# A change to a kernel

A Trainium2 kernel in Tile for eight cores. Each change is traced through the code before it is run; then its result is given, and at the end why.

## The inputs

From the reference program:

~~~python
kernel_name = 'mk_xattn_ffn_d1_seqx_r4_b64dce'
~~~

The reference program's inputs, by name, type and shape, before any split over the cores:

~~~text
x: bfloat16 [8, 512, 256]
ctx_1024: bfloat16 [8, 512, 256]
L0_xattn_Wq: bfloat16 [256, 256]
L0_xattn_bq: bfloat16 [256]
L0_xattn_Wk: bfloat16 [256, 256]
L0_xattn_bk: bfloat16 [256]
L0_xattn_Wv: bfloat16 [256, 256]
L0_xattn_bv: bfloat16 [256]
L0_xattn_Wo: bfloat16 [256, 256]
L0_xattn_bo: bfloat16 [256]
L0_ffn_W1: bfloat16 [8, 1024, 256]
L0_ffn_b1: bfloat16 [8, 1024]
L0_ffn_W2: bfloat16 [8, 256, 1024]
L0_ffn_b2: bfloat16 [8, 256]
~~~

## The kernel

This version passes the check below.

~~~python
from concourse import bass, mybir
from concourse.replica_groups import get_cc_xor_peer_info
BF = mybir.dt.bfloat16
F32 = mybir.dt.float32
I32 = mybir.dt.int32
ACTF = mybir.ActivationFunctionType
ALU = mybir.AluOpType
AX = mybir.AxisListType
ET = mybir.EngineType
NH, HD, S, D, DI = 16, 16, 512, 256, 1024
KT = 4
NC = 4
LN_EPS = 1e-5
HP = HD + 1
SAFE_SQ = (4.0 * 60.0) ** 2
IF_SLOT = 10
def input_shard_spec():
    cores = ("core_a", "core_b", "hbm")
    return {
        "x": (cores, None, None),
        "ctx_1024": (cores, None, None),
        "L0_ffn_W1": (cores, None, None),
        "L0_ffn_b1": (cores, None),
        "L0_ffn_W2": (cores, None, None),
        "L0_ffn_b2": (cores, None),
    }
def _unit_groups():
    return [list(range(u, min(u + 3, NC * NH))) for u in range(0, NC * NH, 3)]
def kernel(tc, ins, outs):
    nc = tc.nc
    out = outs[0]
    x_d, ctx_d = ins["x"], ins["ctx_1024"]
    wq_d, wk_d, wv_d, wo_d = (ins["L0_xattn_W" + k] for k in "qkvo")
    bq_d, bk_d, bv_d, bo_d = (ins["L0_xattn_b" + k] for k in "qkvo")
    w1_d, b1_d, w2_d, b2_d = (ins["L0_ffn_" + k] for k in ("W1", "b1", "W2", "b2"))
    PE, ACT, DVE, POOL, SP = ET.PE, ET.Activation, ET.DVE, ET.Pool, ET.SP
    with (
        tc.sbuf_pool(name="sb", bufs=1) as sb,
        tc.sbuf_pool(name="wk", bufs=2) as wk,
        tc.psum_pool(name="ps", bufs=1) as ps,
    ):
        recv = [sb.tile([128, 7, D], BF, name=f"recv{c}") for c in range(NC)]
        osb = [sb.tile([128, D], BF, name=f"osb{c}") for c in range(NC)]
        P = [ps.tile([128, 512], F32, name=f"p{k}", offset=2048 * k) for k in range(6)]
        pv = ps.tile([128, 512], F32, name="pv", offset=2048 * 6)
        m0 = ps.tile([128, 512], F32, name="m0", offset=2048 * 7)
        scB = ps.tile([128, 3, 512], F32, name="scB", offset=0)
        scA = ps.tile([128, 3, 512], F32, name="scA", offset=2048 * 3)
        sc = [scB, scA]
        def bf(t):
            return t.bitcast(BF)
        ctxn = sb.tile([128, KT, D], BF, name="ctxn")
        xn_nat = sb.tile([128, NC, D], BF, name="xn_nat")
        wqn = sb.tile([128, 2, D], BF, name="wqn")
        wkn = sb.tile([128, 2, D], BF, name="wkn")
        wvn = sb.tile([128, 2, D], BF, name="wvn")
        won = sb.tile([128, 2, D], BF, name="won")
        w1n = sb.tile([128, 8, D], BF, name="w1n")
        w2n = sb.tile([128, 2, DI], BF, name="w2n")
        brow = sb.tile([12, 128], BF, name="brow")
        b1r = sb.tile([128, DI], BF, name="b1r")
        bvr = sb.tile([128, D], BF, name="bvr")
        ident = sb.tile([128, 128], BF, name="ident")
        zer = sb.tile([128, 512], BF, name="zer")
        wkT = sb.tile([128, 2, NH, 32], BF, name="wkT")
        wqT = sb.tile([128, 2, NH, 32], BF, name="wqT")
        v_aug = sb.tile([128, KT, NH, HP], BF, name="v_aug")
        nhalf = sb.tile([128, NC], F32, name="nhalf")
        blk = sb.tile([128, 4], BF, name="blk")
        xv = x_d[0].rearrange("(p t) d -> p t d", t=NC)
        w3 = lambda w: w[:, :].rearrange("(o p) d -> p o d", p=128)
        browp = brow[:].rearrange("r (j e) -> r j e", e=32)
        nc.sync.dma_start(out=xn_nat[:, 0, :], in_=xv[:, 0, :])
        nc.scalar.dma_start(out=wkn[:], in_=w3(wk_d))
        nc.sync.dma_start(out=ctxn[:], in_=ctx_d[0].rearrange("(p t) d -> p t d", t=KT))
        nc.vector.memset(zer[:], 0.0)
        nc.vector.memset(brow[:], 0.0)
        nc.gpsimd.memset(ident[:], 0.0)
        nc.gpsimd.affine_select(
            out=ident[:], in_=ident[:], compare_op=ALU.not_equal, fill=1.0, base=0,
            pattern=[[-1, 128]], channel_multiplier=1,
        )
        nc.vector.memset(browp[0:4, :, HD : HD + 1], 1.0)
        nc.sync.dma_start(out=wqn[:], in_=w3(wq_d))
        nc.scalar.dma_start(out=browp[0:4, :, 0:HD], in_=bk_d[:].rearrange("(g j d) -> g j d", j=4, d=HD))
        nc.sync.dma_start(out=browp[4:8, :, 0:HD], in_=bq_d[:].rearrange("(g j d) -> g j d", j=4, d=HD))
        nc.vector.memset(wkT[:, 0, :, :], 0.0)
        nc.vector.memset(wkT[:, 1, :, :], 0.0)
        nc.vector.memset(wqT[:, 0, :, :], 0.0)
        nc.vector.memset(wqT[:, 1, :, :], 0.0)
        nc.gpsimd.memset(nhalf[:], -0.5)
        nc.sync.dma_start(out=wvn[:], in_=w3(wv_d))
        nc.sync.dma_start(out=xn_nat[:, 1:NC, :], in_=xv[:, 1:NC, :])
        nc.sync.dma_start(out=brow[8:10, :], in_=bo_d[:].rearrange("(k p) -> k p", p=128))
        nc.sync.dma_start(out=brow[10:12, :], in_=b2_d[0].rearrange("(k p) -> k p", p=128))
        nc.sync.dma_start(out=w2n[:], in_=w2_d[0].rearrange("(o p) d -> p o d", p=128))
        nc.sync.dma_start(out=won[:], in_=w3(wo_d))
        nc.sync.dma_start(out=w1n[:], in_=w1_d[0].rearrange("(k p) d -> p k d", p=128))
        nc.sync.dma_start(out=b1r[:], in_=b1_d[0:1, :].to_broadcast([128, DI]))
        nc.sync.dma_start(out=bvr[:], in_=bv_d[:].rearrange("(a d) -> a d", a=1).to_broadcast([128, D]))
        ctxT = sb.tile([128, 2, S], BF, name="ctxT")
        qT = sb.tile([128, NC, 4, 128], BF, name="qT")
        kT = sb.tile([128, 4, S], BF, name="kT")
        bcol = sb.tile([128, 12], F32, name="bcol")
        mv1 = sb.tile([128, NC, 2], F32, name="mv1")
        ve1 = sb.tile([128, NC], F32, name="ve1")
        rs1 = sb.tile([128, NC], F32, name="rs1")
        xln = sb.tile([128, NC, D], BF, name="xln")
        xT = sb.tile([128, NC, 2, 128], BF, name="xT")
        xbT = sb.tile([128, NC, 2, 128], BF, name="xbT")
        wvT = sb.tile([128, 2, D], BF, name="wvT")
        w2T = sb.tile([128, 8, D], BF, name="w2T")
        weff = sb.tile([128, 2, D], BF, name="weff")
        cen = sb.tile([128, 256], BF, name="cen")
        wg = sb.tile([128, 2, 512], BF, name="wg")
        ri = sb.tile([128, 2, 512], BF, name="ri")
        bop = sb.tile([128, 2], F32, name="bop")
        beffb = sb.tile([128, 4, 128], BF, name="beffb")
        beff = sb.tile([128, D], F32, name="beff")
        ksq = sb.tile([128, 4, S], BF, name="ksq")
        qsq = sb.tile([128, 4, S], BF, name="qsq")
        sq = sb.tile([128, 2, 128], BF, name="sq")
        pb1 = sb.tile([128, 2, DI], F32, name="pb1")
        pbv = sb.tile([128, 2, D], F32, name="pbv")
        bcs = sb.tile([128, 4], F32, name="bcs")
        bob = sb.tile([128, D], F32, name="bob")
        xb = sb.tile([128, NC - 1, D], F32, name="xb")
        def tr(dst, src):
            p = src.shape[0]
            nc.tensor.transpose(dst, src, ident[0:p, 0:p])
        def ln1_stats(c):
            st = wk.tile([128, 6], F32, name="st1")
            nc.vector.bn_stats(st[:], xn_nat[:, c, :])
            nc.vector.bn_aggr(mv1[:, c, :], st[:])
        def ln1_rstd(c0, c1):
            nc.vector.tensor_scalar(ve1[:, c0:c1], mv1[:, c0:c1, 1], LN_EPS, None, op0=ALU.add)
            nc.gpsimd.tensor_tensor(rs1[:, c0:c1], ve1[:, c0:c1], nhalf[:, c0:c1], op=ALU.pow)
        def ln1_apply(c, eng):
            eng.tensor_scalar(
                xln[:, c, :], xn_nat[:, c, :], mv1[:, c, 0:1], rs1[:, c : c + 1],
                op0=ALU.subtract, op1=ALU.mult,
            )
        def k_project(g, bank, act=False):
            for kb in range(2):
                nc.tensor.matmul(
                    bank, wkT[:, kb, 4 * g : 4 * g + 4, :].rearrange("p h d -> p (h d)"),
                    ctxT[:, kb, :], start=kb == 0, stop=kb == 1,
                )
            if act:
                nc.scalar.activation(kT[:, g, :], bank, ACTF.Identity, bias=bcol[:, g : g + 1])
            else:
                nc.vector.tensor_scalar(kT[:, g, :], bank, bcol[:, g : g + 1], None, op0=ALU.add)
        def q_mms(c, g, bank):
            for kb in range(2):
                nc.tensor.matmul(
                    bank[:, g * 128 : (g + 1) * 128],
                    wqT[:, kb, 4 * g : 4 * g + 4, :].rearrange("p h d -> p (h d)"),
                    xT[:, c, kb, :], start=kb == 0, stop=kb == 1,
                )
        def q_evac(c, g0, g1, bank):
            nc.vector.tensor_tensor(
                qT[:, c, g0:g1, :], bank[:, g0 * 128 : g1 * 128].rearrange("p (g t) -> p g t", t=128),
                bcol[:, 4 + g0 : 4 + g1].unsqueeze(2).to_broadcast([128, g1 - g0, 128]), op=ALU.add,
            )
        def q_project(c, bank):
            for g in range(4):
                q_mms(c, g, bank)
            q_evac(c, 0, 4, bank)
        groups = _unit_groups()
        NG = len(groups)
        exu = sb.tile([128, 45, 512], BF, name="exu")
        ex = [exu[:, gr[0] % 45 : gr[0] % 45 + len(gr), :] for gr in groups]
        def scores(i):
            for kt in range(KT):
                for s, u in enumerate(groups[i]):
                    c, h = divmod(u, NH)
                    g, j = divmod(h, 4)
                    r = slice(32 * j, 32 * j + HP)
                    nc.tensor.matmul(
                        sc[i % 2][:, s, kt * 128 : (kt + 1) * 128],
                        kT[r, g, kt * 128 : (kt + 1) * 128], qT[r, c, g, :],
                        start=True, stop=True,
                    )
        def expo(i):
            n = len(groups[i])
            nc.scalar.activation(ex[i], sc[i % 2][:, 0:n, :], ACTF.Exp, scale=0.25)
        group_of = {u: (i, s) for i, gr in enumerate(groups) for s, u in enumerate(gr)}
        cn = [sb.tile([128, NH, HD], BF, name=f"cn{c}") for c in range(NC)]
        pvb = [pv] * NC
        def pv_unit(u):
            c, h = divmod(u, NH)
            i, s = group_of[u]
            for kt in range(KT):
                nc.tensor.matmul(
                    pvb[c][:, h * HP : (h + 1) * HP],
                    ex[i][:, s, kt * 128 : (kt + 1) * 128], v_aug[:, kt, h, :],
                    start=kt == 0, stop=kt == KT - 1,
                )
        def norm(c, h0, h1):
            rc = wk.tile([128, NH], F32, name="rc")
            pvv = pvb[c][:, 0 : NH * HP].rearrange("p (h d) -> p h d", d=HP)
            nc.vector.reciprocal(rc[:, h0:h1], pvv[:, h0:h1, HD])
            nc.vector.tensor_tensor(
                cn[c][:, h0:h1, :], pvv[:, h0:h1, 0:HD],
                rc[:, h0:h1].unsqueeze(2).to_broadcast([128, h1 - h0, HD]), op=ALU.mult,
            )
        def warm(n, bank):
            for _ in range(n):
                nc.tensor.matmul(bank, zer[:, 0:128], zer[:], start=True, stop=True)
        man = tc.manual_schedule(engines={PE, ACT, DVE, POOL})
        man.__enter__()
        warm(6, P[3][:])
        ln1_stats(0)
        ln1_rstd(0, 1)
        ct = [bf(P[0][:])[:, 0:512], bf(P[1][:])[:, 0:512]]
        for kb in range(2):
            for t in range(KT):
                tr(ct[kb][:, t * 128 : (t + 1) * 128], ctxn[:, t, kb * 128 : (kb + 1) * 128])
            nc.scalar.copy(ctxT[:, kb, :], ct[kb])
        def w_tr(dst, wn, o):
            for kb in range(2):
                tr(dst[:, kb * 128 : (kb + 1) * 128], wn[:, o, kb * 128 : (kb + 1) * 128])
        def w_evac(dst, o, src):
            nc.vector.tensor_copy(
                dst[:, :, 8 * o : 8 * o + 8, 0:HD], src.rearrange("p (k h d) -> p k h d", k=2, d=HD)
            )
        ln1_apply(0, nc.vector)
        wk_ps, wq_ps = bf(P[2][:]), bf(pv[:])
        w_tr(wk_ps[:, 0:256], wkn, 0)
        w_evac(wkT, 0, wk_ps[:, 0:256])
        xt_ps = bf(m0[:])
        for kb in range(2):
            tr(xt_ps[:, kb * 128 : (kb + 1) * 128], xln[:, 0, kb * 128 : (kb + 1) * 128])
        nc.vector.tensor_copy(xT[:, 0, :, :], xt_ps[:, 0:256].rearrange("p (k t) -> p k t", k=2))
        w_tr(wq_ps[:, 0:256], wqn, 0)
        w_evac(wqT, 0, wq_ps[:, 0:256])
        b_ps = bf(P[2][:])[:, 0:8]
        tr(b_ps, brow[0:8, :])
        nc.scalar.copy(bcol[:, 0:8], b_ps)
        for half, bank in ((0, P[4]), (1, P[5])):
            for kb in range(2):
                nc.tensor.matmul(
                    bank[:, 0:256], wkT[:, kb, 0:4, :].rearrange("p h d -> p (h d)"),
                    ctxT[:, kb, half * 256 : (half + 1) * 256], start=kb == 0, stop=kb == 1,
                )
        q_mms(0, 0, m0[:])
        nc.scalar.activation(kT[:, 0, 0:256], P[4][:, 0:256], ACTF.Identity, bias=bcol[:, 0:1])
        q_evac(0, 0, 1, m0[:])
        nc.scalar.activation(kT[:, 0, 256:512], P[5][:, 0:256], ACTF.Identity, bias=bcol[:, 0:1])
        k_project(1, P[3][:], act=True)
        q_mms(0, 1, pv[:])
        q_evac(0, 1, 2, pv[:])
        p1 = bf(P[4][:])
        w_tr(p1[:, 0:256], wkn, 1)
        w_tr(p1[:, 256:512], wqn, 1)
        w_evac(wkT, 1, p1[:, 0:256])
        w_evac(wqT, 1, p1[:, 256:512])
        outv = out[:, :, :].rearrange("b (p t) d -> t p b d", t=NC)
        def gather(cc, c):
            for arm in tc.SwitchCoreId([ET.Pool, ET.SP]):
                rank = arm.logical % 8
                if rank == 0:
                    total = 0
                    for r in range(1, 8):
                        base = (arm.logical % 128) + r
                        total += get_cc_xor_peer_info(base, r, node_id_4=arm.node_id_4).peer_dma_mask.bit_count()
                    nc.sync.dma_start(out=outv[c, :, 0, :], in_=osb[c][:])
                    if c == 0:
                        cc.wait_entry_barrier(synchronizes=[r[:] for r in recv])
                    cc.wait_inc(cc.sems[c], total, acquire=[recv[c][:]])
                    nc.sync.dma_start(out=outv[c, :, 1:8, :], in_=recv[c][:])
                else:
                    peer = get_cc_xor_peer_info(arm.logical % 128, rank, node_id_4=arm.node_id_4)
                    cc.remote_dma(
                        recv[c][:, rank - 1, :], osb[c][:], remote_sem=cc.sems[c],
                        pid=peer.peer_pid, routing_id=peer.peer_routing_id,
                        dma_engine_mask=peer.peer_dma_mask,
                    )
        def j_fill(n):
            return lambda b: warm(n, b[:])
        def j_wv(b):
            p = bf(b[:])
            for kb in range(2):
                for o in range(2):
                    tr(p[:, kb * 256 + o * 128 : kb * 256 + (o + 1) * 128], wvn[:, o, kb * 128 : (kb + 1) * 128])
            nc.vector.tensor_copy(wvT[:], p[:, 0:512].rearrange("p (k d) -> p k d", k=2))
        def j_v(half):
            def f(b):
                for t2 in range(2):
                    t = half * 2 + t2
                    for kb in range(2):
                        nc.tensor.matmul(
                            b[:, t2 * 256 : (t2 + 1) * 256], ctxT[:, kb, t * 128 : (t + 1) * 128], wvT[:, kb, :],
                            start=kb == 0, stop=kb == 1,
                        )
                nc.vector.tensor_copy(
                    v_aug[:, half * 2 : half * 2 + 2, :, 0:HD],
                    b[:].rearrange("p (t h d) -> p t h d", t=2, d=HD),
                )
            return f
        def j_k(g):
            return lambda b: k_project(g, b[:])
        def j_q0(b):
            q_mms(0, 2, b[:])
            q_mms(0, 3, b[:])
            q_evac(0, 2, 4, b[:])
        def j_stats(c):
            return lambda b: ln1_stats(c)
        def j_rstd(c0, c1):
            return lambda b: ln1_rstd(c0, c1)
        def j_xt(c0, c1):
            def f(b):
                p = bf(b[:])
                for c in range(c0, c1):
                    ln1_apply(c, nc.vector)
                for c in range(c0, c1):
                    for kb in range(2):
                        k = (c - c0) * 2 + kb
                        tr(p[:, k * 128 : (k + 1) * 128], xln[:, c, kb * 128 : (kb + 1) * 128])
                nc.vector.tensor_copy(
                    xT[:, c0:c1, :, :],
                    p[:, 0 : (c1 - c0) * 256].rearrange("p (c k t) -> p c k t", c=c1 - c0, k=2),
                )
            return f
        def j_q(c):
            return lambda b: q_project(c, b[:])
        def j_w2(kh):
            def f(b):
                p = bf(b[:])
                for k in range(4):
                    for o in range(2):
                        kk = kh * 4 + k
                        tr(p[:, k * 256 + o * 128 : k * 256 + (o + 1) * 128], w2n[:, o, kk * 128 : (kk + 1) * 128])
                for k2 in range(2):
                    nc.vector.tensor_copy(
                        w2T[:, kh * 4 + 2 * k2 : kh * 4 + 2 * k2 + 2, :],
                        p[:, k2 * 512 : (k2 + 1) * 512].rearrange("p (k d) -> p k d", k=2),
                    )
            return f
        def j_weff(ib):
            def f(b):
                for k in range(8):
                    nc.tensor.matmul(
                        b[:, ib * 256 : (ib + 1) * 256], w1n[:, k, ib * 128 : (ib + 1) * 128],
                        w2T[:, k, :], start=k == 0, stop=k == 7,
                    )
                if ib == 1:
                    nc.vector.tensor_copy(weff[:], b[:].rearrange("p (k d) -> p k d", k=2))
            return f
        def j_wc(b):
            for ib in range(2):
                for kb in range(2):
                    nc.tensor.matmul(
                        b[:, ib * 256 : (ib + 1) * 256], cen[:, (kb != ib) * 128 : (kb != ib) * 128 + 128],
                        weff[:, kb, :], start=kb == 0, stop=kb == 1,
                    )
            nc.vector.tensor_copy(ri[:, :, 256:512], b[:].rearrange("p (k d) -> p k d", k=2))
        def j_wo(b):
            p = bf(b[:])
            for kb in range(2):
                for o in range(2):
                    tr(p[:, kb * 256 + o * 128 : kb * 256 + (o + 1) * 128], won[:, o, kb * 128 : (kb + 1) * 128])
            nc.vector.tensor_copy(wg[:, :, 0:256], p[:, 0:512].rearrange("p (k d) -> p k d", k=2))
        def j_g(b):
            for ib in range(2):
                for mk in range(2):
                    nc.tensor.matmul(
                        b[:, ib * 256 : (ib + 1) * 256], won[:, mk, ib * 128 : (ib + 1) * 128],
                        ri[:, mk, 256:512], start=mk == 0, stop=mk == 1,
                    )
            nc.vector.tensor_copy(wg[:, :, 256:512], b[:].rearrange("p (k d) -> p k d", k=2))
        def j_bias(b):
            for o in range(2):
                nc.gpsimd.tensor_tensor(pb1[:, o, :], w2n[:, o, :], b1r[:], op=ALU.mult)
                nc.gpsimd.tensor_tensor(pbv[:, o, :], won[:, o, :], bvr[:], op=ALU.mult)
        def j_bias2(b):
            nc.vector.tensor_reduce(bcs[:, 2:4], pb1[:], axis=AX.X, op=ALU.add)
            nc.vector.tensor_reduce(bcs[:, 0:2], pbv[:], axis=AX.X, op=ALU.add)
            nc.vector.tensor_tensor(bcs[:], bcs[:], bcol[:, 8:12], op=ALU.add)
            nc.vector.tensor_copy(bop[:], bcs[:, 0:2])
            nc.vector.tensor_copy(beffb[:], bcs[:].unsqueeze(2).to_broadcast([128, 4, 128]))
        def j_beff(b):
            for o in range(4):
                nc.tensor.matmul(b[:, o * 128 : (o + 1) * 128], beffb[:, o, :], ident[:], start=True, stop=True)
            nc.vector.tensor_copy(bob[:], b[:, 0:256])
            nc.vector.tensor_copy(beff[:], b[:, 256:512])
            nc.gpsimd.tensor_tensor(
                xb[:], xn_nat[:, 0 : NC - 1, :], bob[:].unsqueeze(1).to_broadcast([128, NC - 1, D]), op=ALU.add
            )
        def j_xbt(b):
            p = bf(b[:])
            for kb in range(2):
                for c in range(NC):
                    tr(p[:, (kb * NC + c) * 128 : (kb * NC + c + 1) * 128], xn_nat[:, c, kb * 128 : (kb + 1) * 128])
            for kb in range(2):
                nc.vector.tensor_scalar(
                    xbT[:, :, kb, :], p[:, kb * 512 : (kb + 1) * 512].rearrange("p (c t) -> p c t", c=NC),
                    bop[:, kb : kb + 1], None, op0=ALU.add,
                )
        flag = sb.tile([1, 1], I32, name="flag")
        nm = sb.tile([128, 2], BF, name="nm")
        def j_ksq(b):
            nc.gpsimd.tensor_tensor(ksq[:], kT[:], kT[:], op=ALU.mult)
        def j_qsq(c0, c1, eng):
            def f(b):
                q = qT[:, c0:c1].rearrange("p c g t -> p c (g t)")
                eng.tensor_tensor(qsq[:, c0:c1, :], q, q, op=ALU.mult)
            return f
        def j_mx(v, k):
            def f(b):
                mx = lambda o, a_, b_: nc.vector.tensor_tensor(o, a_, b_, op=ALU.max)
                mx(v[:, 0:2, :], v[:, 0:2, :], v[:, 2:4, :])
                mx(v[:, 0, :], v[:, 0, :], v[:, 1, :])
                mx(v[:, 0, 0:256], v[:, 0, 0:256], v[:, 0, 256:512])
                mx(sq[:, k, :], v[:, 0, 0:128], v[:, 0, 128:256])
            return f
        def j_bc(b):
            tr(bf(b[:])[:, 0:12], brow[:])
            nc.vector.tensor_copy(bcol[:, 8:12], bf(b[:])[:, 8:12])
        def j_n1(b):
            for a_ in range(2):
                nc.tensor.matmul(b[:, 4 * a_ : 4 * a_ + 4], sq[:, a_, :], blk[:], start=True, stop=True)
            nc.vector.tensor_reduce(
                nm[:], b[:, 0:8].rearrange("p (a n) -> p a n", a=2), axis=AX.X, op=ALU.max
            )
        def j_n2(b):
            p = bf(b[:])
            for a in range(2):
                tr(p[0:1, a * 128 : (a + 1) * 128], nm[:, a : a + 1])
            n2 = wk.tile([1, 2], F32, name="n2")
            nc.vector.tensor_reduce(
                n2[:], p[0:1, 0:256].rearrange("p (a n) -> p a n", a=2), axis=AX.X, op=ALU.max
            )
            nc.vector.tensor_scalar(
                flag[:], n2[:, 0:1], n2[:, 1:2], SAFE_SQ, op0=ALU.mult, op1=ALU.is_gt
            )
        def t_tr(c, kb, b):
            tr(b[:, kb * 128 : (kb + 1) * 128],
               cn[c][:, 8 * kb : 8 * kb + 8, :].rearrange("p h d -> p (h d)"))
        cT = [sb.tile([128, 2, 128], BF, name=f"cT{c}") for c in range(NC)]
        def j_t1(c):
            def f(b):
                for kb in range(2):
                    t_tr(c, kb, bf(b[:]))
                nc.vector.tensor_copy(cT[c][:], bf(b[:])[:, 0:256].rearrange("p (k t) -> p k t", k=2))
            return f
        def t_stats(c, x2):
            st = wk.tile([128, 6], F32, name="st2")
            mv = wk.tile([128, 2], F32, name="mv2")
            rs = wk.tile([128, 1], F32, name="rs2")
            ve = wk.tile([128, 1], F32, name="ve2")
            nc.vector.bn_stats(st[:], x2)
            nc.vector.bn_aggr(mv[:], st[:])
            nc.vector.tensor_scalar(ve[:], mv[:, 1:2], LN_EPS, None, op0=ALU.add)
            nc.gpsimd.tensor_tensor(rs[:], ve[:], nhalf[:, 0:1], op=ALU.pow)
            return rs
        def t_out(c, b, x2):
            rs = t_stats(c, x2)
            x2b = wk.tile([128, D], F32, name="x2b")
            nc.vector.tensor_tensor(x2b[:], x2, beff[:], op=ALU.add)
            nc.vector.scalar_tensor_tensor(
                osb[c][:], b[:, 256:512], rs[:, 0:1], x2b[:], op0=ALU.mult, op1=ALU.add
            )
        def j_t2(c, cc):
            def f(b):
                for kb in range(2):
                    nc.tensor.matmul(b[:], cT[c][:, kb, :], wg[:, kb, :], start=kb == 0, stop=False)
                for kb in range(2):
                    nc.tensor.matmul(
                        b[:, 256:512], xbT[:, c, kb, :], ri[:, kb, 256:512], start=False, stop=kb == 1
                    )
                x2 = wk.tile([128, D], F32, name="x2")
                nc.vector.tensor_tensor(x2[:], b[:, 0:256], xb[:, c, :], op=ALU.add)
                t_out(c, b, x2[:])
                gather(cc, c)
            return f
        def row_max_shift():
            nmx = wk.tile([128, NH], F32, name="nmx")
            neg = sb.tile([128, NH, 32], BF, name="neg")
            nc.vector.memset(neg[:], 0.0)
            qs = sb.tile([128, 4, 128], BF, name="qs")
            with tc.For_i(0, NC, 1) as c:
                qc = qT[:, bass.ds(c, 1), :, :].rearrange("p c g t -> p (c g) t")
                nc.vector.tensor_copy(qs[:], qc)
                for h in range(NH):
                    g, j = divmod(h, 4)
                    r = slice(32 * j, 32 * j + HD)
                    bank = scA[:, h % 3, :]
                    nc.tensor.matmul(bank, qs[r, g, :], kT[r, g, :], start=True, stop=True)
                    nc.vector.tensor_reduce(nmx[:, h : h + 1], bank, axis=AX.X, op=ALU.max)
                nc.vector.tensor_scalar(neg[:, :, HD], nmx[:], -1.0, None, op0=ALU.mult)
                p = bf(scB[:, 0, :])
                for g in range(4):
                    tr(p[:, g * 128 : (g + 1) * 128], neg[:, 4 * g : 4 * g + 4, :].rearrange("p h d -> p (h d)"))
                nc.vector.tensor_tensor(qc, qs[:], p[:, 0:512].rearrange("p (g t) -> p g t", g=4), op=ALU.add)
        def redo(i):
            exv = exu[:, 0 : 2 * NH, :].rearrange("p (c g j) (b k q) -> p c g j b k q", c=2, g=4, b=2, k=2)
            ks = sb.tile([128, S], BF, name="ks")
            qs2 = sb.tile([128, 2, 128], BF, name="qs2")
            with tc.For_i(0, 4, 1) as g:
                nc.vector.tensor_copy(ks[:], kT[:, bass.ds(g, 1), :].rearrange("p a s -> p (a s)"))
                nc.vector.tensor_copy(qs2[:], qT[:, 0:2, bass.ds(g, 1), :].rearrange("p c a t -> p c (a t)"))
                for j in range(4):
                    r = slice(32 * j, 32 * j + HP)
                    pair = sc[j % 2][:, 0:2, :].rearrange("p b (k c q) -> p b k c q", k=2, c=2)
                    for kt in range(KT):
                        nc.tensor.matmul(
                            pair[:, kt // 2, kt % 2, :, :], ks[r, kt * 128 : (kt + 1) * 128],
                            qs2[r, :, :], start=True, stop=True,
                        )
                    for c in range(2):
                        nc.scalar.activation(
                            exv[:, c, bass.ds(g, 1), j, :, :, :].rearrange("p a b k q -> p (a b) k q"),
                            pair[:, :, :, c, :], ACTF.Exp, scale=0.25,
                        )
            for k in range(i + 1):
                if groups[k][-1] >= 2 * NH:
                    scores(k)
                    expo(k)
            scores(i + 1)
        with tc.collective(
            replica_groups=[list(range(8))], shared_outs=[r[:] for r in recv], sems=NC
        ) as cc:
            nc.vector.memset(v_aug[:, :, :, HD], 1.0)
            nc.gpsimd.memset(blk[:], 0.0)
            for j in range(4):
                nc.gpsimd.memset(blk[32 * j : 32 * j + HD, j : j + 1], 1.0)
            nc.gpsimd.memset(ri[:, :, 0:256], 0.0)
            for kb in range(2):
                nc.gpsimd.tensor_copy(ri[:, kb, kb * 128 : (kb + 1) * 128], ident[:])
            nc.gpsimd.memset(cen[:], -1.0 / D)
            nc.gpsimd.tensor_tensor(cen[:, 0:128], cen[:, 0:128], ident[:], op=ALU.add)
            jobs = {
                0: [(j_k(2), m0), (j_q0, pv), (j_stats(1), m0), (j_rstd(1, 2), m0)],
                1: [(j_xt(1, 2), m0), (j_k(3), pv), (j_fill(1), m0)],
                2: [(j_q(1), m0), (j_stats(2), m0), (j_stats(3), m0), (j_rstd(2, 4), m0), (j_wv, pv), (j_fill(1), m0)],
                3: [(j_xt(2, 4), m0), (j_v(0), pv), (j_ksq, m0), (j_qsq(0, 2, nc.gpsimd), m0)],
                4: [(j_q(2), m0), (j_v(1), pv)],
                5: [(j_q(3), m0), (j_qsq(2, 4, nc.vector), m0), (j_fill(2), pv)],
                6: [(j_w2(0), m0), (j_mx(ksq, 0), m0), (j_fill(1), pv)],
                7: [(j_w2(1), m0), (j_mx(qsq, 1), m0), (j_n1, pv), (j_bias, pv), (j_fill(1), pv)],
                8: [(j_weff(0), m0), (j_n2, pv), (j_bc, pv)],
                9: [(j_weff(1), m0)],
                10: [(j_wc, m0)],
                11: [(j_wo, m0), (j_bias2, pv)],
                12: [(j_g, m0)],
                13: [(j_beff, m0)],
                14: [(j_xbt, m0)],
                15: [(j_t1(0), m0)],
                16: [(j_t2(0, cc), m0)],
                17: [(j_t1(1), m0)],
                18: [(j_t2(1, cc), m0)],
                19: [(j_t1(2), m0)],
                20: [(j_t2(2, cc), m0)],
            }
            fills = {10: 1, 11: 1}
            done = {"u": 0}
            def pv_step(limit, most):
                n = 0
                while done["u"] < limit and n < most:
                    u = done["u"]
                    pv_unit(u)
                    n += 1
                    done["u"] += 1
                    if u % NH == NH - 1 and u < NC * NH - 1:
                        norm(u // NH, 0, NH)
                        break
            def upto(i):
                return groups[i][0] if i < NG else NC * NH
            scores(0)
            for i in range(NG - 1):
                expo(i)
                scores(i + 1)
                if i == IF_SLOT - 1:
                    v = nc.values_load(flag[0:1, 0:1], engines=[PE, ACT, DVE, POOL, SP], min_val=0, max_val=1)
                if i == IF_SLOT:
                    with tc.If(v > 0):
                        row_max_shift()
                        redo(i)
                for job, b in jobs.get(i, ()):
                    job(b)
                if i >= IF_SLOT:
                    pv_step(upto(i), 6)
                    for _ in range(fills.get(i, 2)):
                        nc.tensor.matmul(
                            pvb[done["u"] // NH][:, 272:512], zer[:, 0:128], zer[:, 0:240], start=True, stop=True
                        )
            L = NC - 1
            expo(NG - 1)
            lasth = upto(NG - 1) % NH
            pv_step(upto(NG - 1), 100)
            norm(L, 0, 8)
            t0 = bf(scB[:, 0, :]) if NG % 2 == 0 else bf(scA[:, 0, :])
            t_tr(L, 0, t0)
            nc.vector.tensor_copy(cT[L][:, 0, :], t0[:, 0:128])
            for kb in range(2):
                nc.tensor.matmul(m0[:], xbT[:, L, kb, :], ri[:, kb, :], start=kb == 0, stop=False)
            nc.tensor.matmul(m0[:], cT[L][:, 0, :], wg[:, 0, :], start=False, stop=False)
            norm(L, 8, lasth)
            pv_step(NC * NH, 100)
            norm(L, lasth, NH)
            t_tr(L, 1, t0)
            nc.vector.tensor_copy(cT[L][:, 1, :], t0[:, 128:256])
            nc.tensor.matmul(m0[:], cT[L][:, 1, :], wg[:, 1, :], start=False, stop=True)
            t_out(L, m0, m0[:, 0:256])
            gather(cc, L)
        man.__exit__(None, None, None)
~~~

## The check

Each version is built for the chip and then run in the instruction-level simulator with its race detector on. The run must end, and the outputs must be finite and agree with the reference within bounds. A version can fail by a data race, a semaphore race, a deadlock, NaN or inf, wrong values, a read of memory that it has not written, or a refusal by the build. The simulator fills memory that was never written with NaN and refuses most reads of bytes that still belong to an earlier tile. Tile gives a tile its slot at its first write; tiles of one tag take their slots in the order in which the code first writes them, while other ready work may be reordered; a deadlock over slots is found when the kernel is built.

## Change 1, to the kernel above

~~~diff
--- before.py
+++ after.py
@@ -13,7 +13,7 @@
 LN_EPS = 1e-5
 HP = HD + 1
 SAFE_SQ = (4.0 * 60.0) ** 2
-IF_SLOT = 10
+IF_SLOT = 11
 def input_shard_spec():
     cores = ("core_a", "core_b", "hbm")
     return {
@@ -121,7 +121,7 @@
         qsq = sb.tile([128, 4, S], BF, name="qsq")
         sq = sb.tile([128, 2, 128], BF, name="sq")
         pb1 = sb.tile([128, 2, DI], F32, name="pb1")
-        pbv = sb.tile([128, 2, D], F32, name="pbv")
+        pbs = sb.tile([128, 4, D], F32, name="pbs")
         bcs = sb.tile([128, 4], F32, name="bcs")
         bob = sb.tile([128, D], F32, name="bob")
         xb = sb.tile([128, NC - 1, D], F32, name="xb")
@@ -370,12 +370,15 @@
                     )
             nc.vector.tensor_copy(wg[:, :, 256:512], b[:].rearrange("p (k d) -> p k d", k=2))
         def j_bias(b):
+            add = lambda o, a_, b_: nc.gpsimd.tensor_tensor(o, a_, b_, op=ALU.add)
             for o in range(2):
                 nc.gpsimd.tensor_tensor(pb1[:, o, :], w2n[:, o, :], b1r[:], op=ALU.mult)
-                nc.gpsimd.tensor_tensor(pbv[:, o, :], won[:, o, :], bvr[:], op=ALU.mult)
+                nc.gpsimd.tensor_tensor(pbs[:, o, :], won[:, o, :], bvr[:], op=ALU.mult)
+            add(pb1[:, :, 0:512], pb1[:, :, 0:512], pb1[:, :, 512:1024])
+            add(pbs[:, 2:4, :], pb1[:, :, 0:256], pb1[:, :, 256:512])
+            add(pbs[:, :, 0:128], pbs[:, :, 0:128], pbs[:, :, 128:256])
         def j_bias2(b):
-            nc.vector.tensor_reduce(bcs[:, 2:4], pb1[:], axis=AX.X, op=ALU.add)
-            nc.vector.tensor_reduce(bcs[:, 0:2], pbv[:], axis=AX.X, op=ALU.add)
+            nc.vector.tensor_reduce(bcs[:], pbs[:, :, 0:128], axis=AX.X, op=ALU.add)
             nc.vector.tensor_tensor(bcs[:], bcs[:], bcol[:, 8:12], op=ALU.add)
             nc.vector.tensor_copy(bop[:], bcs[:, 0:2])
             nc.vector.tensor_copy(beffb[:], bcs[:].unsqueeze(2).to_broadcast([128, 4, 128]))
@@ -531,29 +534,29 @@
             nc.gpsimd.memset(cen[:], -1.0 / D)
             nc.gpsimd.tensor_tensor(cen[:, 0:128], cen[:, 0:128], ident[:], op=ALU.add)
             jobs = {
-                0: [(j_k(2), m0), (j_q0, pv), (j_stats(1), m0), (j_rstd(1, 2), m0)],
-                1: [(j_xt(1, 2), m0), (j_k(3), pv), (j_fill(1), m0)],
-                2: [(j_q(1), m0), (j_stats(2), m0), (j_stats(3), m0), (j_rstd(2, 4), m0), (j_wv, pv), (j_fill(1), m0)],
-                3: [(j_xt(2, 4), m0), (j_v(0), pv), (j_ksq, m0), (j_qsq(0, 2, nc.gpsimd), m0)],
-                4: [(j_q(2), m0), (j_v(1), pv)],
-                5: [(j_q(3), m0), (j_qsq(2, 4, nc.vector), m0), (j_fill(2), pv)],
-                6: [(j_w2(0), m0), (j_mx(ksq, 0), m0), (j_fill(1), pv)],
-                7: [(j_w2(1), m0), (j_mx(qsq, 1), m0), (j_n1, pv), (j_bias, pv), (j_fill(1), pv)],
-                8: [(j_weff(0), m0), (j_n2, pv), (j_bc, pv)],
-                9: [(j_weff(1), m0)],
-                10: [(j_wc, m0)],
-                11: [(j_wo, m0), (j_bias2, pv)],
-                12: [(j_g, m0)],
-                13: [(j_beff, m0)],
-                14: [(j_xbt, m0)],
-                15: [(j_t1(0), m0)],
-                16: [(j_t2(0, cc), m0)],
+                -1: [(j_stats(1), m0), (j_stats(2), m0), (j_rstd(1, 3), m0)],
+                0: [(j_k(2), m0), (j_q0, pv), (j_fill(3), m0)],
+                1: [(j_xt(1, 2), m0), (j_k(3), pv), (j_stats(3), m0), (j_rstd(3, 4), m0), (j_fill(2), m0)],
+                2: [(j_q(1), m0), (j_xt(2, 4), pv), (j_fill(1), m0)],
+                3: [(j_q(2), m0), (j_wv, pv), (j_ksq, m0), (j_qsq(0, 2, nc.gpsimd), m0)],
+                4: [(j_q(3), m0), (j_v(0), pv)],
+                5: [(j_v(1), pv), (j_w2(0), m0), (j_qsq(2, 4, nc.vector), m0)],
+                6: [(j_w2(1), m0), (j_mx(ksq, 0), m0), (j_fill(1), pv)],
+                7: [(j_weff(0), m0), (j_mx(qsq, 1), m0), (j_bias, pv)],
+                8: [(j_n1, pv), (j_weff(1), m0)],
+                9: [(j_n2, pv), (j_wc, m0), (j_bc, pv)],
+                10: [(j_wo, m0)],
+                11: [(j_g, m0), (j_bias2, pv)],
+                12: [(j_beff, m0)],
+                13: [(j_xbt, m0)],
+                14: [(j_t1(0), m0)],
+                15: [(j_t2(0, cc), m0)],
                 17: [(j_t1(1), m0)],
                 18: [(j_t2(1, cc), m0)],
                 19: [(j_t1(2), m0)],
                 20: [(j_t2(2, cc), m0)],
             }
-            fills = {10: 1, 11: 1}
+            fills = {15: 0, 18: 0, 20: 0}
             done = {"u": 0}
             def pv_step(limit, most):
                 n = 0
@@ -565,9 +568,12 @@
                     if u % NH == NH - 1 and u < NC * NH - 1:
                         norm(u // NH, 0, NH)
                         break
+                return n
             def upto(i):
                 return groups[i][0] if i < NG else NC * NH
             scores(0)
+            for job, b in jobs[-1]:
+                job(b)
             for i in range(NG - 1):
                 expo(i)
                 scores(i + 1)
@@ -577,14 +583,15 @@
                     with tc.If(v > 0):
                         row_max_shift()
                         redo(i)
+                left = 0
+                if i >= IF_SLOT:
+                    left = 6 - pv_step(upto(i), 6)
                 for job, b in jobs.get(i, ()):
                     job(b)
                 if i >= IF_SLOT:
-                    pv_step(upto(i), 6)
-                    for _ in range(fills.get(i, 2)):
-                        nc.tensor.matmul(
-                            pvb[done["u"] // NH][:, 272:512], zer[:, 0:128], zer[:, 0:240], start=True, stop=True
-                        )
+                    for _ in range(fills.get(i, 3)):
+                        nc.tensor.matmul(pv[:, 272:512], zer[:, 0:128], zer[:, 0:240], start=True, stop=True)
+                    pv_step(upto(i), left)
             L = NC - 1
             expo(NG - 1)
             lasth = upto(NG - 1) % NH
~~~

### Trace

1. The diff, hunk by hunk.
 - `IF_SLOT` 10 → 11: slot of `values_load`, the `tc.If`, `redo(i)` and the first PV trip.
 - `pbv [128,2,256]` F32 → `pbs [128,4,256]` F32 (2048 → 4096 bytes per partition).
 - `j_bias`: three added Pool adds over `pb1` and `pbs`. `j_bias2`: one reduce over `pbs[:, :, 0:128]` instead of two.
 - `jobs`: new key -1, most jobs moved, banks `m0` and `pv`. `fills` changed to {15: 0, 18: 0, 20: 0}, default now 3.
 - `pv_step` returns `n`.
 - `jobs[-1]` runs after `scores(0)`.
 - The first PV step moves before the jobs, with `left` issued after the fills, which now go to `pv[:, 272:512]`.

2. Flag and branch. Who writes `flag` before the load? `values_load` is issued at i=10, before the jobs of 10. `j_n2` runs at 9, `j_n1` at 8, `j_mx(qsq, 1)` at 7 and `j_mx(ksq, 0)` at 6. `j_ksq` at 3 reads `kT`, whose last group comes from `j_k(3)` at 1. `j_qsq(0, 2)` at 3 reads `qT[:,0]` from `j_q0` (0) and `qT[:,1]` from `j_q(1)` (2). `j_qsq(2, 4)` at 5 reads q(2) from 3 and q(3) from 4. Every producer is earlier.

3. Does `redo(11)` restore everything? At i=11 groups 0..11 have been exponentiated (units 0..35) and `scores(12)` sits in `sc[0]`. The loop over g rewrites `exu` slots 0..31. Then `groups[k][-1] >= 2 * NH`: group 10 is [30,31,32], last 32, so it is redone through scB; group 11 is [33,34,35], redone through scA; then `scores(12)` goes to scB again. `row_max_shift` uses scA and `scB[:, 0, :]`. The old scA content was consumed by `expo(11)`, and the scB content is regenerated. Does any PV unit read an old `ex`? The first `pv_step` is under `i >= IF_SLOT` and stands after the If, so none does. Nothing in `m0` is live across the branch: `j_wo` at 10 was copied out. This closes.

4. Scores against projections. `scores(i + 1)` is issued before the jobs of i.
 - scores(1), units 3,4,5: heads in g=0,1, prepared before the loop.
 - scores(2) at i=1, units 6,7,8: unit 8 needs g=2, from `j_k(2)` and `j_q0` at 0.
 - scores(4) at i=3, units 12..14: g=3, from `j_k(3)` at 1.
 - scores(5) at i=4, units 16,17: c=1, from `j_q(1)` at 2.
 - scores(10) at i=9, unit 32: c=2, from `j_q(2)` at 3.
 - scores(16) at i=15, unit 48: c=3, from `j_q(3)` at 4.

5. Layer norm of x. Key -1 does stats 1 and 2, then `j_rstd(1, 3)`, writing `rs1[:,1:3]`. `j_xt(1, 2)` at 1 reads rs 1. Stats 3 and `j_rstd(3, 4)` come at 1, and `j_xt(2, 4)` at 2 reads rs 2 and 3. It uses bank `pv` as bf16, columns 0..511, of 1024 available. `j_q(2)` at 3 and `j_q(3)` at 4 read its `xT`. Tag `st1` has two slots, and each is released by `bn_aggr`, issued before the next allocation. No wait points forward.

6. The held value in `m0`. `j_weff(0)` at 7 fills `m0[:,0:256]` and is copied out only by `j_weff(1)` at 8. Does anything write `m0` between? The rest of slot 7 is `j_mx` (SBUF only) and `j_bias` (SBUF only); slot 8 starts with `j_n1` on `pv`. The slot-7 list has no `j_fill`. The `start` of the second half clears bits of the bank and not data, as the Trainium skill's PSUM page states, and the first group is complete. The half survives.

7. Weight chain. `j_w2(0)` at 5 and `j_w2(1)` at 6 give all eight `w2T` blocks before weff at 7. weff (8) → `j_wc` (9) → `j_g` (11), with `j_wo` at 10 filling the other half of `wg`. `j_wv` (3) → `j_v(0)` (4), `j_v(1)` (5), complete before PV at 11. Both `j_v` calls and `j_wv` are evacuated from `pv` before the next PE write, through tracked tile dependencies.

8. Bias arithmetic. `pb1` is [128,2,1024]. The first add has three operands of [128,2,512], its output exactly on its first input, elementwise. The second writes `pbs[:, 2:4, :]`, [128,2,256]. The third has [128,4,128] operands. The surviving 128 columns hold the whole sum of 1024 for o=2,3 and of 256 for o=0,1. The reduce gives [128,4]: columns 0:2 are Wo·bv, 2:4 are W2·b1, matching `bcol[:, 8:10]` = bo and `bcol[:, 10:12]` = b2 by the `brow` rows. Is Pool legal here? All operands are SBUF F32, and no PSUM is touched. Could one Pool add read stale data of the one before? The Trainium skill's GPSIMD page warns about a different core's partitions; here each partition feeds itself, and the semaphores for data dependencies come from Tile.

9. Order of the bias chain. `j_bias` at 7, `j_bc` at 9 (bank `pv`, after `j_n2` has been read), `j_bias2` at 11, `j_beff` at 12, `j_xbt` at 13. `bop` and `beffb` are written at 11. The job at 11 is labelled `pv` but touches no bank, so the PV results already in `pv` from the step before it are safe. Jobs at 12 and later all name `m0`.

10. PV trips, by hand.
 - i=11: units 0..5, n=6, left 0.
 - i=12: 6..11.
 - i=13: limit 39; 12..15, norm(0), n=4; after jobs and fills, left 2: units 16,17.
 - i=14: 18..23; `j_t1(0)` reads `cn[0]` from 13.
 - i=15: 24..29; `j_t2(0)` reads cT, wg, xbT, xb, beff, all earlier.
 - i=16: 30,31, norm(1), n=2; left 4: 32..35.
 - i=17: 36..41; `j_t1(1)` reads `cn[1]` from 16.
 - i=18: 42..47, norm(2), n=6, left 0.
 - i=19: 48..53; `j_t1(2)` reads `cn[2]`.
 - i=20: 54..59, left 0.
 - Tail: 60..62, then 63.
 Does a fill break an accumulation? Each unit runs its four kt matmuls without interruption, and fills in columns 272..511 fall between units. `norm` reads columns 0..271; the next PE write to the bank waits on it through bank-level tracking.

11. Reuse of `exu`. expo(15) writes slots 0..2, whose units 0..2 were consumed at i=11. expo(20) writes 15..17, last read at i=13. expo(21) writes slot 18, read at i=14. On the reading side, limit 3i keeps units below group i, whose `expo` has been issued. No slot is overwritten early or read early.

12. Gather. `gather(cc, 0)` moves from 16 to 15; 1, 2 and L keep their order, each with its own `cc.sems[c]` and `osb[c]`. The entry barrier still stands before the first wait on rank 0. Only the instant changes.

13. Space: `exu` 46080, `recv` 14336 and the remaining tiles add to roughly 155 KB before the 2 KiB growth, far from the roughly 208 KiB usable. The `m0` tail after `j_t2(2)` at 20 is unchanged.

14. Weighing. No fault was found. The riskiest new access is the first PV step placed ahead of jobs that carry the label `pv`; it closes because from slot 11 on only `j_bias2` has that label and it uses no bank. Second is the half of weff held in `m0` from 7 to 8, closed by the absence of an `m0` writer between. The forecast is that the version passes.

Verdict before the run: it passes the check (chance of passing: 94 in 100).

### Result

The version passed the check.

## Why change 1 passed

A near version read memory that it had not written, or went out of bounds:

~~~text
concourse.bass_interp.WorkerFailure: Worker process crashed during simulation: 1 (exit code 1), 2 (exit code 1), 3 (exit code 1), 4 (exit code 1), 5 (exit code 1), 6 (exit code 1), 7 (exit code 1), 8 (exit code 1)
Worker 1 raised RuntimeError: Attempt to read data for sbuf tensor flag_254 (id: 65) accessed memory that's uninitialized
(The other workers' errors are in this exception's `raised`, and on stderr.)
~~~

From that version to this one:

~~~diff
--- before.py
+++ after.py
@@ -14,5 +14,5 @@
 HP = HD + 1
 SAFE_SQ = (4.0 * 60.0) ** 2
-IF_SLOT = 10
+IF_SLOT = 11
 def input_shard_spec():
     cores = ("core_a", "core_b", "hbm")
@@ -546,11 +546,10 @@
                 8: [(j_n1, pv), (j_weff(1), m0)],
                 9: [(j_n2, pv), (j_wc, m0), (j_bc, pv)],
-                10: [(j_fill(1), m0)],
-                11: [(j_wo, m0), (j_bias2, pv)],
-                12: [(j_g, m0)],
-                13: [(j_beff, m0)],
-                14: [(j_xbt, m0)],
-                15: [(j_t1(0), m0)],
-                16: [(j_t2(0, cc), m0)],
+                10: [(j_wo, m0)],
+                11: [(j_g, m0), (j_bias2, pv)],
+                12: [(j_beff, m0)],
+                13: [(j_xbt, m0)],
+                14: [(j_t1(0), m0)],
+                15: [(j_t2(0, cc), m0)],
                 17: [(j_t1(1), m0)],
                 18: [(j_t2(1, cc), m0)],
@@ -558,5 +557,5 @@
                 20: [(j_t2(2, cc), m0)],
             }
-            fills = {16: 0, 18: 0, 20: 0}
+            fills = {15: 0, 18: 0, 20: 0}
             done = {"u": 0}
             def pv_step(limit, most):
@@ -570,4 +569,5 @@
                         norm(u // NH, 0, NH)
                         break
+                return n
             def upto(i):
                 return groups[i][0] if i < NG else NC * NH
@@ -584,12 +584,13 @@
                         row_max_shift()
                         redo(i)
+                left = 0
+                if i >= IF_SLOT:
+                    left = 6 - pv_step(upto(i), 6)
                 for job, b in jobs.get(i, ()):
                     job(b)
                 if i >= IF_SLOT:
-                    pv_step(upto(i), 6)
                     for _ in range(fills.get(i, 3)):
-                        nc.tensor.matmul(
-                            pvb[done["u"] // NH][:, 272:512], zer[:, 0:128], zer[:, 0:240], start=True, stop=True
-                        )
+                        nc.tensor.matmul(pv[:, 272:512], zer[:, 0:128], zer[:, 0:240], start=True, stop=True)
+                    pv_step(upto(i), left)
             L = NC - 1
             expo(NG - 1)
~~~

The easiest place to break is the moment when `flag` is read. `values_load(flag[0:1, 0:1], ...)` is issued at `i == IF_SLOT - 1`, after `expo(i)` and `scores(i + 1)` but before the loop `for job, b in jobs.get(i, ())`. The job that writes `flag`, `j_n2`, now stands in slot 9.

The near version had `IF_SLOT = 10` with `j_n2` in the same slot 9. The load at i=9 therefore came before the only write of `flag`. The message names that tile: "sbuf tensor flag_254 ... accessed memory that's uninitialized". With `IF_SLOT = 11` the load falls at i=10, one slot after `j_n2`. The passing kernel before the change had `j_n2` in slot 8 and its load at i=9.

The rule comes from the code's order and the message: the writer's job slot must be at most `IF_SLOT - 2`, since a job in slot `IF_SLOT - 1` is issued after the load.

The later branch also moves the first PV trip to i=11. That stays sound because `pv_step` stands after `redo(i)`; `left = 6 - pv_step(upto(i), 6)` gives the rest of each budget of six after the jobs. Units 0..2 are read at i=11, long before `expo(15)` rewrites their `exu` slots.

On a chip. No chip run of this version is shown, and a pass in the simulator leaves that open.

The trace in hindsight. The forecast was right. Step 2 decided it: the load at i=10, with `j_n2` at 9. It closes the very risk that the near version's run shows, although step 14 names the early PV step as the riskiest access. The PV trips of step 10 (16 and 17 at i=13, 32..35 at i=16, 60..62 and 63 in the tail) and the slot reuse of step 11 recount correctly. The result settles, for the simulator, the in-place Pool adds of step 8, the half of weff held in `m0` and the space estimate. Whether the run took the `tc.If` arm is not shown, so the reasoning on `redo` in step 3 rests on the code alone. No step rested on a left-out line.

To carry over. When jobs are moved between slots of an unrolled schedule and a register load stands ahead of its slot's jobs, check that the job writing the loaded tile is in a strictly earlier slot than the load.
